# A change to a kernel

A Trainium2 kernel in raw Bass. Each change is traced through the code before it is run; then its result is given, and at the end why.

## The inputs

From the reference program:

~~~python
kernel_name = 'mk_vit_tower_d1_tok_img768_r4_cbe535'
~~~

The reference program's inputs, by name, type and shape:

~~~text
x: float32 [64, 3, 224, 224]
L0_tok_decode_weights: float32 [196, 192, 256]
L0_tok_decode_biases: float32 [196, 192]
L0_tok_merge_weights: float32 [196, 3]
L0_tok_merge_biases: float32 [196]
L0_attn_Wq: float32 [192, 768]
L0_attn_Wk: float32 [192, 768]
L0_attn_Wv: float32 [192, 384]
L0_attn_Wg: float32 [192, 384]
L0_attn_Wo: float32 [384, 192]
L0_attn_gn_weight: float32 [384]
L0_attn_gn_bias: float32 [384]
L0_ffn_switch_w: float32 [192, 8]
L0_ffn_switch_b: float32 [8]
L0_ffn_w1: float32 [8, 192, 768]
L0_ffn_b1: float32 [8, 768]
L0_ffn_w2: float32 [8, 768, 192]
L0_ffn_b2: float32 [8, 192]
~~~

## The kernel

This version passes the check below. Parts that the changes do not touch are left out, as marked.

~~~python
from contextlib import ExitStack
import numpy as np
import concourse.bass as bass
from concourse import mybir
ALU = mybir.AluOpType
ACT = mybir.ActivationFunctionType
AX = mybir.AxisListType
F32 = mybir.dt.float32
I32 = mybir.dt.int32
U32 = mybir.dt.uint32
BF16 = mybir.dt.bfloat16
B = 64
C = 3
N = 196
PD = 256
D = 192
H = 6
DQK = 128
DV = 64
E = 8
F = 768
HALF = N // 2
KC = PD // 128
DC = 96
ND = D // DC
NP = H // 2
NT = 2 * B
PAIRS = B // 2
TOKENS = B * N
CAP = int(1.25 * TOKENS / E)
EPS = 1e-5
RING = 7
# ... lines 33 to 38 stand in the diff
SLOTS = 4
NG += -NG % SLOTS
ROW = D + 4
EMPTY = 16384.0
PSTEPS = 28
ISTEPS = 14
TRIES = 2 * SLOTS - 1
PROUNDS = PSTEPS // TRIES
EARLY = PROUNDS + ISTEPS // TRIES
ROUNDS_OF_GROUPS = NG // SLOTS
FIXES = -(-EARLY * SLOTS // (ROUNDS_OF_GROUPS - EARLY))
assert FIXES <= SLOTS and FIXES * (ROUNDS_OF_GROUPS - EARLY) == EARLY * SLOTS
def constants():
    f = np.float32
    pos = np.arange(N, dtype=f)
    half = DQK // 2
    inv = (f(1.0) / f(10000.0) ** (np.arange(half, dtype=f) / f(half))).astype(f)
    angle = pos[:, None] * inv[None, :]
    zeta = (np.arange(half, dtype=f) + f(half)) / f(DQK)
    cos_t = np.zeros((128, 2, N), f)
    sin_t = np.zeros((128, 2, N), f)
    for k, sign in enumerate((1.0, -1.0)):
        decay = zeta[None, :] ** (f(sign) * pos[:, None] / f(512.0))
        c = (np.cos(angle) * decay).T.astype(f)
        s = (np.sin(angle) * decay).T.astype(f)
        cos_t[:, k] = np.concatenate([c, c])
        sin_t[:, k] = np.concatenate([-s, s])
    gam = np.array([1.0 - 2.0 ** (-(5 + h)) for h in range(H)], dtype=f)
    diff = pos[:, None] - pos[None, :]
    dm = gam[:, None, None] ** np.maximum(diff, 0)[None] * (diff >= 0).astype(f)[None]
    row = np.maximum(dm.sum(-1, keepdims=True), 1e-6)
    dm = (dm / np.sqrt(row) * DQK ** -0.5).astype(f)
    dmt = dm.transpose(2, 0, 1)
    mask = np.concatenate([dmt[:HALF], dmt[HALF:, :, HALF:]], axis=2)
    blk = np.zeros((128, 128), f)
    blk[:64, :64] = blk[64:, 64:] = 1.0 / 64
    steps = np.zeros((PSTEPS + ISTEPS,), f)
    steps[:PSTEPS] = 0.5 ** np.arange(1, PSTEPS + 1)
    steps[PSTEPS:] = 2.0 ** np.arange(ISTEPS - 1, -1, -1)
    tid = (np.arange(NT)[None, :] * HALF + np.arange(HALF)[:, None]).astype(f)
    NK = -(-TOKENS // G)
    fill = np.zeros((128, 2 * ROW), f)
    fill[:, ROW - 1] = fill[:, 2 * ROW - 1] = EMPTY
    regs = (np.arange(E) * REGION).astype(f)
    return {
        "c_cos": cos_t.reshape(128, -1), "c_sin": sin_t.reshape(128, -1),
        "c_mask": np.ascontiguousarray(mask).reshape(HALF, -1),
        "c_block": blk, "c_ident": np.eye(128, dtype=f),
        "c_before": np.triu(np.ones((HALF, HALF), f), 1),
        "c_steps": np.broadcast_to(steps, (HALF, PSTEPS + ISTEPS)).copy(),
        "c_tid": tid,
        "c_region": np.broadcast_to(regs, (HALF, E)).copy(),
        "c_expert": np.broadcast_to(np.tile(np.arange(E, dtype=f), 4), (HALF, 4 * E)).copy(),
        "c_fill": fill,
        "c_sizes": np.broadcast_to(np.arange(NK, dtype=f) * G, (E, NK)).reshape(1, -1).copy(),
        "c_upto": np.tril(np.ones((E, E), f)).reshape(1, -1),
        "c_group": np.arange(NG, dtype=f).reshape(1, -1),
    }
class Chain:
    def __init__(self, eng, sem):
        self.eng, self.sem, self.n, self.off = eng, sem, 0, None
    def now(self):
        return self.n if self.off is None else self.off + self.n
# ... lines 102 to 108 left out
    def link(self, ins, alone=None):
        self.n += 1
        ins.then_inc(self.sem, 1)
        wait = self.eng.wait_ge(self.sem, self.now())
        if alone is not None:
            wait.then_inc(alone, 1)
def later(r):
    return not isinstance(r, int) or r > 0
# ... lines 117 to 125 left out
def tokenize(nc, a, h_dram, bias_dram, xT):
    with ExitStack() as ctx:
        def sb(name, shape, dt=F32):
            return ctx.enter_context(nc.sbuf_tensor("tok_" + name, shape, dt))
        def sem(name):
            return ctx.enter_context(nc.semaphore(name))
# ... lines 132 to 145 left out
        ident = sb("ident", [128, 128])
# ... lines 147 to 151 left out
        banks = [ctx.enter_context(nc.psum_tensor(f"tok{i}", [128, 512], F32)) for i in range(8)]
# ... lines 153 to 157 left out
        h_out = [sem(f"tok_h_out{s}") for s in range(RING)]
# ... lines 159 to 165 left out
        block = ctx.enter_context(nc.Block())
        @block.sync
        def _(sp):
# ... lines 169 to 172 left out
            def load(j, s):
                sp.dma_start(patches[:, s], a["patches"][bass.ds(j, 1)].rearrange("o p x -> (o p) x")).then_inc(pair_in[s], 16)
            def load_bias(j, s):
                sp.dma_start(brow[:, s], bias_dram[bass.ds(j, 1)]).then_inc(brow_in[s], 16)
            def store(j, s):
                sp.dma_start(h_dram[bass.ds(j, 1)].rearrange("o u b f -> (o u b) f"), hs[:, s]).then_inc(h_out[s], 16)
            load(0, 0)
            sp.dma_start(ident[:], a["c_ident"]).then_inc(const_in, 16)
# ... lines 181 to 197 left out
            for s in range(RING):
                sp.wait_ge(h_out[s], 16 * ROUNDS)
# ... lines 200 to 204 left out
        def _(act):
            act.wait_ge(const_in, 32)
            act.wait_ge(setup, 2)
            def scale_first_channel(r, s):
                act.wait_ge(pair_in[s], r * 16 + 16)
                for u in range(2):
                    ins = act.activation(mix[:, s, u], pix[:, s, u, 0], ACT.Copy,
                                         scale=mwb[:, bass.ds(r * (RING * 2 * C) + (s * 2 + u) * C, 1)])
                ins.then_inc(scaled, 1)
            def copy_h(r, s):
                act.wait_ge(multiplied, r * RING + (s + 1))
                if later(r):
                    act.wait_ge(h_out[s], r * 16)
# ... lines 218 to 221 left out
            def copy_xt(r, s):
                act.wait_ge(turned, r * RING + (s + 1))
                for c in range(ND):
                    src = banks[TB[s]][0:DC, c * 128:(c + 1) * 128].rearrange("p (u b) -> p u b", u=2)
                    dst = xT.rearrange("p b c (u i) -> p c u b i", u=2)[:, c, :, :, bass.ds(r * RING + s, 1)]
                    ins = act.activation(dst.rearrange("p u b o -> p u (b o)"), src, ACT.Copy)
                ins.then_inc(xt_copied, 1)
            def step(r, s):
                scale_first_channel(r, s)
                if later(r) or s >= 1:
                    copy_h(*before(r, s, 1))
                if later(r) or s >= 2:
                    root(*before(r, s, 2))
                if later(r) or s >= 4:
# ... lines 236 to 248 left out
        def _(dve):
# ... lines 250 to 258 left out
            def merge_channels(r, s):
                dve.wait_ge(scaled, r * RING + (s + 1))
                for c in range(1, C):
                    for u in range(2):
                        ins = dve.scalar_tensor_tensor(
                            out=mix[:, s, u], in0=pix[:, s, u, c],
                            scalar=mwb[:, bass.ds(r * (RING * 2 * C) + (s * 2 + u) * C + c, 1)],
# ... lines 266 to 280 left out
            def step(r, s):
                merge_channels(r, s)
                if later(r) or s >= 1:
                    count(*before(r, s, 1))
                if later(r) or s >= 2:
# ... lines 286 to 297 left out
        def _(pe):
            pe.wait_ge(const_in, 32)
            pe.wait_ge(setup, 2)
            def product(r, s):
                pe.wait_ge(mixed, r * RING + (s + 1))
                if later(r) or s >= back(HB, s):
# ... lines 304 to 312 left out
            def turn(r, s):
                pe.wait_ge(normed, r * RING + (s + 1))
                if later(r) or s >= back(TB, s):
                    pe.wait_ge(xt_copied, r * RING + (s + 1 - back(TB, s)))
                for c in range(ND):
                    ins = pe.transpose(banks[TB[s]][0:DC, c * 128:(c + 1) * 128], xn[:, s, c * DC:(c + 1) * DC], ident[:])
                ins.then_inc(turned, 1)
            def step(r, s):
                product(r, s)
                if later(r) or s >= 3:
# ... lines 323 to 331 left out
class Plan:
    def __init__(self, ctx, nc, a):
        def sb(name, shape, dt=F32):
            return ctx.enter_context(nc.sbuf_tensor("plan_" + name, shape, dt))
# ... lines 336 to 353 left out
def plan_groups(dve, chain, plan, over, below, past, count, groups):
# ... lines 355 to 367 left out
    chain.link(dve.tensor_scalar(valid[:], g_e[:], float(E), float(G), ALU.is_lt, ALU.mult))
# ... lines 369 to 373 left out
def attend(nc, a, h_dram, z_dram, xT, prob, count, groups):
    with ExitStack() as ctx:
        def sb(name, shape, dt=F32):
            return ctx.enter_context(nc.sbuf_tensor("att_" + name, shape, dt))
        def sem(name):
            return ctx.enter_context(nc.semaphore(name))
        wq = sb("wq", [DC, ND, H * DQK])
        wk = sb("wk", [DC, ND, H * DQK])
        wv = sb("wv", [DC, ND, H * DV])
        wg = sb("wg", [DC, ND, H * DV])
# ... lines 384 to 386 left out
        sw = sb("sw", [DC, ND, E])
# ... lines 388 to 392 left out
        ident = sb("ident2", [128, 128])
        earlier = sb("earlier", [HALF, HALF])
        ones = sb("ones2", [HALF, HALF])
        tid = sb("tid", [HALF, NT])
        plan = Plan(ctx, nc, a)
        expert = sb("expert", [HALF, 4, E])
        x = sb("x", [DC, 2, ND, N])
# ... lines 400 to 417 left out
        xf = sb("xf", [HALF, 4, D])
        xfT = sb("xfT", [DC, 2, ND, N])
# ... lines 420 to 428 left out
        qk_bank = [ctx.enter_context(nc.psum_tensor(f"qk{i}", [128, 512], F32)) for i in range(3)]
        s_bank = [ctx.enter_context(nc.psum_tensor(f"s{i}", [128, 512], F32)) for i in range(2)]
        o_bank = ctx.enter_context(nc.psum_tensor("o_bank", [128, 512], F32))
        ma = ctx.enter_context(nc.psum_tensor("ma", [128, 512], F32))
        mb = ctx.enter_context(nc.psum_tensor("mb", [128, 512], F32))
        v_weights_in, qk_weights_in, weights_in = sem("v_weights_in"), sem("qk_weights_in"), sem("weights_in")
# ... lines 435 to 446 left out
        xf_ready, xf_turned, xfT_copied = sem("xf_ready"), sem("xf_turned"), sem("xfT_copied")
# ... lines 448 to 452 left out
        block = ctx.enter_context(nc.Block())
        qk_loads = [(wq, "Wq"), (wk, "Wk"), (cos_t, "c_cos"), (sin_t, "c_sin")]
        loads = [(wg, "Wg"), (wo, "Wo"), (gnw, "gn_w"), (gnb, "gn_b"),
                 (sw, "sw"), (swb, "sb"), (mask, "c_mask"),
                 (block64, "c_block"), (ident, "c_ident"), (earlier, "c_before"), (tid, "c_tid"),
# ... lines 458 to 461 left out
        def mark_empty(queue, experts_of_queue):
            queue.wait_ge(plan_in, 16 * len(plan.loads))
            queue.wait_ge(ends_ready, 1)
            for e in experts_of_queue:
                end = queue.value_load(plan.ends[0:1, e:e + 1], min_val=0, max_val=ZROWS - G)
                queue.dma_start(z_dram[bass.ds(end, G)].rearrange("(t p) f -> p t f", t=2), plan.fill[:]).then_inc(filled, 16)
        @block.sync
        def _(sp):
            def load_x(b, i):
                sp.dma_start(x[:, i], xT[:, bass.ds(b, 1)].rearrange("p o c n -> p (o c) n")).then_inc(x_in[i], 16)
            def load_residual(p):
                for i in range(2):
                    sp.dma_start(hres[:, i * 2:i * 2 + 2],
                                 h_dram[:, :, bass.ds(p * 2 + i, 1)].rearrange("q t i f -> q t (i f)")).then_inc(res_in, 16)
# ... lines 476 to 478 left out
            for k, (t, name) in enumerate(qk_loads + loads):
                dst = t[:] if len(t.shape) == 2 else t[:].rearrange("p x y -> p (x y)")
                src = a[name] if len(a[name].shape) == 2 else a[name].rearrange("p x y -> p (x y)")
                sp.dma_start(dst, src).then_inc(qk_weights_in if k < len(qk_loads) else weights_in, 16)
# ... lines 483 to 501 left out
        def _(pe):
            pe.wait_ge(v_weights_in, 16)
            def product(out, lhs, rhs):
                for c in range(ND):
                    ins = pe.matmul(out, lhs(c), rhs(c), start=(c == 0), stop=(c == ND - 1))
# ... lines 507 to 522 left out
            def project(p, i, n):
                b = p * 2 + i
                if later(b) or n >= 3:
# ... lines 526 to 532 left out
            def scores(p, i, hp):
                b = p * 2 + i
                pe.wait_ge(qk_rotated, b * 6 + (2 * hp + 2))
                for j in range(2):
                    h = 2 * hp + j
                    if later(b) or h >= 2:
# ... lines 539 to 543 left out
            def outputs(p, i, hp):
                b = p * 2 + i
                pe.wait_ge(s_decayed, b * 6 + (2 * hp + 2))
                if later(b) or hp >= 1:
                    pe.wait_ge(o_copied, b * 3 + hp)
                for j in range(2):
                    h = 2 * hp + j
                    at = slice(j * DV, (j + 1) * DV)
                    pe.matmul(o_bank[at, 0:N], v[:, i, 0, h * DV:(h + 1) * DV], sm[:, h, 0:N], start=True, stop=False)
                    ins = pe.matmul(o_bank[at, HALF:N], v[:, i, 1, h * DV:(h + 1) * DV], sm[:, h, N:N + HALF],
# ... lines 554 to 569 left out
            def turn(tail, i, *free):
# ... lines 571 to 573 left out
                for c in range(ND):
                    for t in range(2):
                        ins = pe.transpose(bank[0:DC, c * N + t * HALF:c * N + (t + 1) * HALF],
                                           xf[:, i * 2 + t, c * DC:(c + 1) * DC], ident[0:HALF, 0:HALF])
                ins.then_inc(xf_turned, 1)
            def logits(tail):
                pe.wait_ge(xfT_copied, tail * 2 + 2)
                for t in range(4):
                    for c in range(ND):
                        ins = pe.matmul(ma[0:HALF, t * E:(t + 1) * E],
                                        xfT[:, t // 2, c, t % 2 * HALF:(t % 2 + 1) * HALF], sw[:, c],
                                        start=(c == 0), stop=(c == ND - 1))
# ... lines 586 to 593 left out
            def finish(p, i, hp, what):
                if i == 1:
                    what(p, 0, hp)
                elif later(p):
                    what(p - 1, 1, hp)
            def first_image(p, par):
                b = p * 2
                tail, routing = later(p), later(p) and later(p - 1)
# ... lines 602 to 608 left out
                if not tail:
                    pe.wait_ge(weights_in, ALL_IN)
# ... lines 611 to 634 left out
            def second_image(p, par):
                b = p * 2 + 1
                tail, routing = later(p), later(p) and later(p - 1)
# ... lines 638 to 680 left out
        def _(act):
            def copy_outputs(p, par, i, hp):
                act.wait_ge(o_made, (p * 2 + i) * 3 + (hp + 1))
                if i == 0 and hp == 0 and later(p) and later(p - 1):
                    act.wait_ge(wo_made, (p - 1) * 2)
                act.activation(cc[:, par, i, hp], o_bank[:, 0:N], ACT.Copy).then_inc(o_copied, 1)
            def copy_xfT(tail, i):
                act.wait_ge(xf_turned, tail * 2 + (i + 1))
                act.activation(xfT[:, i].rearrange("p c n -> p (c n)"), (mb, ma)[i][0:DC, 0:ND * N],
                               ACT.Copy).then_inc(xfT_copied, 1)
# ... lines 691 to 693 left out
            def swap(b, n):
                act.wait_ge(qk_made, b * 6 + (n + 1))
                if later(b) or n >= 3:
# ... lines 697 to 705 left out
            def half_tanh(p, par, i, part):
                act.wait_ge(g_made, (p * 2 + i) * 2 + (part + 1))
                if later(p) and later(p - 1):
# ... lines 709 to 718 left out
            def finish(p, par, i, hp):
                if i == 1:
                    copy_outputs(p, par, 0, hp)
                elif later(p):
                    copy_outputs(p - 1, 1 - par, 1, hp)
            def image(p, par, i):
                b = p * 2 + i
                routing = i == 0 and later(p) and later(p - 1)
# ... lines 727 to 736 left out
                if i == 1 and later(p):
# ... lines 738 to 769 left out
        def _(pool):
            def rotate(b, n):
# ... lines 772 to 775 left out
                if later(b):
                    pool.wait_ge(s_made, b * 6 - (4 - n // 2 * 2))
                pool.tensor_tensor(rot[:, n], straight[:, n % 3], swapped[:, n % 3], ALU.add).then_inc(qk_rotated, 1)
            def dispatch(tail):
                pool.wait_ge(slots_ready, tail + 1).then_inc(alone, 1)
                for t in range(4):
                    pool.indirect_dma_start(z_dram, bass.IndirectOffsetOnAxis(ap=slot_i[:, t:t + 1], axis=0),
                                            row[:, t], None).then_inc(rows_out, 16)
            def pair(p):
                for n in range(2 * NP):
                    rotate(p * 2, n)
                if later(p) and later(p - 1):
# ... lines 788 to 799 left out
        def _(dve):
# ... lines 801 to 834 left out
            def straighten(p, i, n):
                b = p * 2 + i
                dve.wait_ge(qk_swapped, b * 6 + (n + 1))
                if later(b) or n >= 3:
# ... lines 839 to 841 left out
            def decay(p, i, hp):
                b = p * 2 + i
                for j in range(2):
                    h = 2 * hp + j
                    dve.wait_ge(s_made, b * 6 + (h + 1))
                    if later(b):
# ... lines 848 to 861 left out
            def add_residual(tail, i):
                if i == 0:
                    dve.wait_ge(res_in, tail * 32 + 32)
                    if later(tail):
                        dve.wait_ge(rows_out, tail * 64)
                dve.wait_ge(wo_made, tail * 2 + (i + 1))
                at = slice(i * 2, i * 2 + 2)
                dve.tensor_tensor(row[:, at, 0:D], (ma, mb)[i][0:HALF, 0:2 * D].rearrange("p (t f) -> p t f", t=2),
                                  hres[:, at], ALU.add).then_inc(res_added, 1)
# ... lines 871 to 878 left out
            def second_layernorm(tail):
# ... lines 880 to 883 left out
                for t in range(4):
                    ins = dve.tensor_scalar(xf[:, t], row[:, t, 0:D], lmv[:, t, 0:1], ly[:, t:t + 1],
# ... lines 886 to 894 left out
            def route_tokens(tail):
# ... lines 896 to 906 left out
                dve.tensor_tensor(prob.rearrange("p e t -> p t e")[:, bass.ds(tail * 4, 4), :], chosen[:, 0:4],
                                  row[:, :, D + 2:D + 3].broadcast_to(wide), ALU.mult)
                chain.link(dve.tensor_copy(row[:, :, D + 3], tid[:, bass.ds(tail * 4, 4)]))
# ... lines 910 to 918 left out
            def first_image(p, par):
                tail, routing = later(p), later(p) and later(p - 1)
# ... lines 921 to 924 left out
                else:
                    dve.wait_ge(weights_in, ALL_IN)
# ... lines 927 to 946 left out
            def second_image(p, par):
                tail = later(p)
                straighten(p, 1, 0)
                straighten(p, 1, 1)
                decay(p, 0, 2)
                gates(p, par, 1)
                if tail:
                    gate_outputs(p - 1, 1 - par)
                straighten(p, 1, 2)
                straighten(p, 1, 3)
                output_statistics(p, par, 0)
                if tail:
                    add_residual(p - 1, 0)
                decay(p, 1, 0)
                straighten(p, 1, 4)
                if tail:
                    add_residual(p - 1, 1)
                straighten(p, 1, 5)
                decay(p, 1, 1)
                if tail:
                    row_statistics(p - 1)
                    second_layernorm(p - 1)
            def pair(p, par):
                first_image(p, par)
                second_image(p, par)
            pair(0, 0)
            pair(1, 1)
            with dve.Fori(1, PAIRS // 2) as r:
                chain.enter(r - 1, PER_ROUND)
                for par in range(2):
                    pair(r * 2 + par, par)
            chain.leave(PAIRS // 2 - 1)
            decay(PAIRS - 1, 1, 2)
            shift_logits(PAIRS - 2)
            route_tokens(PAIRS - 2)
            output_statistics(PAIRS - 1, 1, 1)
            prepare_statistics()
            read_group_statistics(PAIRS - 1)
            scale_groupnorm(PAIRS - 1)
            place_tokens(PAIRS - 2)
            gate_outputs(PAIRS - 1, 1)
            for i in range(2):
                add_residual(PAIRS - 1, i)
            row_statistics(PAIRS - 1)
            second_layernorm(PAIRS - 1)
            shift_logits(PAIRS - 1)
            route_tokens(PAIRS - 1)
            place_tokens(PAIRS - 1)
            dve.memset(plan.ends[:, E:E + 1], E * REGION)
            dve.tensor_copy(plan.ends[:, 0:E], count[0:1]).then_inc(ends_ready, 1)
            dve.wait_ge(plan_in, 16 * len(plan.loads))
            scratch = [straight[0:1, i].rearrange("p j n -> p (j n)") for i in range(2)]
            scratch.append(swapped[0:1].rearrange("p i j n -> p (i j n)"))
            plan_groups(dve, chain, plan,
                        scratch[0][:, 0:E * plan.NK].rearrange("p (e k) -> p e k", e=E),
                        scratch[1][:, 0:E * E].rearrange("p (e k) -> p e k", e=E),
                        scratch[2][:, 0:NG * E].rearrange("p (g e) -> p g e", e=E), count, groups)
PER_ROUND = 96
def experts(nc, a, z_dram, limits_dram, prob, groups, out):
    with ExitStack() as ctx:
        def sb(name, shape, dt=F32):
            return ctx.enter_context(nc.sbuf_tensor("ffn_" + name, shape, dt))
        def sem(name):
# ... lines 1010 to 1023 stand in the diff
        y = sb("y", [128, S, T, D])
        token = sb("token", [128, S, T], U32)
        above = sb("above", [128, S, T])
        same = sb("same", [128, S, T])
        mine = sb("mine", [128, S, T])
        rest = sb("rest", [128, S, T])
        ident = sb("ident", [128, 128])
        fix_rows = sb("fix_rows", [128, FIXES, T, ROW])
        fix_lim = sb("fix_lim", [128, FIXES, 2])
        fix_kept = sb("fix_kept", [128, FIXES, T])
        fix_same = sb("fix_same", [128, FIXES, T])
        fix_xf = sb("fix_xf", [128, FIXES, T, D])
        fix_y = sb("fix_y", [128, FIXES, T, D])
        fix_token = sb("fix_token", [128, FIXES, T], U32)
        steps = sb("steps", [HALF, PSTEPS + ISTEPS])
        tid = sb("tid", [HALF, NT])
        ones = sb("ones", [HALF, HALF], BF16)
        hit = sb("hit", [HALF, E, NT], BF16)
        twos = sb("twos", [HALF, E, NT // 2], BF16)
        fours = sb("fours", [HALF, E, NT // 4], BF16)
        unlike = sb("unlike", [HALF, E, NT])
        late = sb("late", [HALF, E, NT])
        hits = sb("hits", [HALF, E])
        limit = sb("limit", [HALF, E, 2])
        trial = sb("trial", [HALF, E])
# ... lines 1049 to 1058 stand in the diff
        xf_made, xf_turned, xfT_copied = sem("ffn_xf_made"), sem("ffn_xf_turned"), sem("ffn_xfT_copied")
        h_made, h_active, o_made = sem("ffn_h_made"), sem("ffn_h_active"), sem("ffn_o_made")
        o_read, y_made = sem("ffn_o_read"), sem("ffn_y_made")
        y_out = [sem(f"ffn_y_out{s}") for s in range(S)]
        chain_sem, alone = sem("ffn_chain"), sem("ffn_alone")
        block = ctx.enter_context(nc.Block())
        lim_in = [sem(f"lim_in{s}") for s in range(S)]
        fix_in = [sem(f"fix_in{j}") for j in range(FIXES)]
        fix_out = [sem(f"fix_out{j}") for j in range(FIXES)]
        fix_made, tables_in, ones_made = sem("fix_made"), sem("search_tables_in"), sem("search_ones")
# ... lines 1069 to 1074 stand in the diff
        def _(sp):
            def load(g, s):
# ... lines 1077 to 1083 stand in the diff
            def load_limit(g, s):
                e = sp.value_load(groups[0:1, bass.ds(g, 1), 0], min_val=0, max_val=E - 1)
                sp.dma_start(lim[:, s], limits_dram[bass.ds(e, 1)].broadcast_to([128, 2])).then_inc(lim_in[s], 16)
            def load_fix(f, j):
                e = sp.value_load(groups[0:1, bass.ds(f, 1), 0], min_val=0, max_val=E - 1)
                r = sp.value_load(groups[0:1, bass.ds(f, 1), 1], min_val=0, max_val=ZROWS - G)
                sp.dma_start(fix_rows[:, j], z_dram[bass.ds(r, G)].rearrange("(t p) f -> p t f", p=128)).then_inc(fix_in[j], 16)
                sp.dma_start(fix_lim[:, j], limits_dram[bass.ds(e, 1)].broadcast_to([128, 2])).then_inc(fix_in[j], 16)
            def free_slot(i, s):
                sp.wait_ge(y_made, i * S + (s + 1 - S))
            load(0, 0)
            sp.dma_start(ident[:], a["c_ident"]).then_inc(ident_in, 16)
            sp.dma_start(steps[:], a["c_steps"]).then_inc(tables_in, 16)
            sp.dma_start(tid[:], a["c_tid"]).then_inc(tables_in, 16)
            for s in range(1, S):
                load(s, s)
            with sp.Fori(1, EARLY) as i:
                for s in range(S):
                    free_slot(i, s)
                    load(i * S + s, s)
            for s in range(S - 1):
                free_slot(EARLY, s)
                load(EARLY * S + s, s)
            sp.wait_ge(limits_ready, EARLY - PROUNDS)
            sp.dma_start(limits_dram.rearrange("e x -> (e x)").unsqueeze(0),
                         limit[0:1].rearrange("p e x -> p (e x)")).then_inc(limits_out, 16)
            sp.wait_ge(limits_out, 16)
            for s in range(S):
                load_limit(EARLY * S + s, s)
            free_slot(EARLY, S - 1)
            load(EARLY * S + S - 1, S - 1)
            for j in range(FIXES):
                load_fix(j, j)
            with sp.Fori(EARLY + 1, ROUNDS_OF_GROUPS) as i:
                for s in range(S):
                    free_slot(i, s)
                    load(i * S + s, s)
                    load_limit(i * S + s, s)
                    if s < FIXES:
                        sp.wait_ge(fix_made, i * FIXES + (s + 1 - (EARLY + 1) * FIXES))
                        load_fix(i * FIXES + (s - EARLY * FIXES), s)
        @block.vector
        def _(dve):
            chain = Chain(dve, chain_sem)
            wide = [HALF, E, NT]
            def normalize(i, s):
                dve.wait_ge(rows_in[s], i * 16 + 16)
                for t in range(T):
                    ins = dve.tensor_scalar(xf[:, s, t], rows[:, s, t, 0:D], rows[:, s, t, D:D + 1],
                                            rows[:, s, t, D + 1:D + 2], ALU.subtract, ALU.mult)
                ins.then_inc(xf_made, 1)
            def number_tokens(i, s):
                if later(i):
                    dve.wait_ge(y_out[s], i * (T * 16))
                return dve.tensor_copy(token[:, s], rows[:, s, :, D + 3])
            def weigh(i, s):
                p, number = rows[:, s, :, D + 2], rows[:, s, :, D + 3]
                dve.wait_ge(lim_in[s], i * 16 - (EARLY - 1) * 16)
                dve.tensor_scalar(above[:, s], p, lim[:, s, 0:1], None, ALU.is_gt)
                chain.link(dve.tensor_scalar(same[:, s], p, lim[:, s, 0:1], None, ALU.is_equal))
                chain.link(dve.scalar_tensor_tensor(out=same[:, s], in0=number, scalar=lim[:, s, 1:2], in1=same[:, s],
                                                    op0=ALU.is_le, op1=ALU.mult))
                chain.link(dve.tensor_tensor(above[:, s], above[:, s], same[:, s], ALU.add))
                chain.link(dve.tensor_tensor(mine[:, s], p, above[:, s], ALU.mult))
                chain.link(dve.tensor_tensor(rest[:, s], p, mine[:, s], ALU.subtract))
                for t in range(T):
                    ins = dve.scalar_tensor_tensor(out=base[:, s, t], in0=xf[:, s, t], scalar=rest[:, s, t:t + 1],
                                                   in1=rows[:, s, t, 0:D], op0=ALU.mult, op1=ALU.add)
                chain.link(ins)
            def combine(i, s, weight, rest):
                dve.wait_ge(o_made, group_of(i, s) + 1)
                src = o_bank[s % 2][:, 0:T * D].rearrange("p (t f) -> p t f", t=T)
                dve.tensor_tensor(made[:, s], src, b2[:, s].unsqueeze(1).broadcast_to([128, T, D]),
                                  ALU.add).then_inc(o_read, 1)
                dve.wait_ge(o_read, group_of(i, s) + 1)
                for t in range(T):
                    ins = dve.scalar_tensor_tensor(out=y[:, s, t], in0=made[:, s, t], scalar=weight(t),
                                                   in1=rest(t), op0=ALU.mult, op1=ALU.add)
# ... lines 1162 to 1171 left out
            def try_limit(k, phase):
                step = steps[:, bass.ds(k, 1)]
# ... lines 1174 to 1176 left out
            def sum_hits(n):
                dve.wait_ge(summed, n + 1)
                chain.link(dve.tensor_reduce(hits[:], total[0:HALF, 0:E * SPAN].rearrange("p (e k) -> p e k", e=E),
                                             AX.X, ALU.add))
            def judge(k, phase):
# ... lines 1182 to 1186 left out
                chain.link(dve.scalar_tensor_tensor(out=limit[:, :, phase], in0=good[:], scalar=steps[:, bass.ds(k, 1)],
# ... lines 1188 to 1200 left out
                combine(i, s, lambda t: rows[:, s, t, D + 2:D + 3], lambda t: rows[:, s, t, 0:D])
            def settle_ties():
                fold_hits(dve.tensor_tensor(hit[:], prob, limit[:, :, 0:1].broadcast_to(wide), ALU.is_gt))
                sum_hits(PSTEPS)
                chain.link(dve.tensor_scalar(short[:], hits[:], -1.0, float(CAP), ALU.mult, ALU.add))
                chain.link(dve.tensor_tensor(unlike[:], prob, limit[:, :, 0:1].broadcast_to(wide), ALU.not_equal))
                chain.link(dve.scalar_tensor_tensor(out=late[:], in0=unlike[:], scalar=2 * EMPTY,
                                                    in1=tid[:].unsqueeze(1).broadcast_to(wide), op0=ALU.mult, op1=ALU.add))
            def fix(i, j):
                dve.wait_ge(fix_in[j], i * 32 - (EARLY - 1) * 32)
                p, number = fix_rows[:, j, :, D + 2], fix_rows[:, j, :, D + 3]
                if not isinstance(i, int) or i > EARLY:
                    dve.wait_ge(fix_out[j], i * (T * 16) - EARLY * T * 16)
                for t in range(T):
                    dve.tensor_scalar(fix_xf[:, j, t], fix_rows[:, j, t, 0:D], fix_rows[:, j, t, D:D + 1],
                                      fix_rows[:, j, t, D + 1:D + 2], ALU.subtract, ALU.mult)
                dve.tensor_scalar(fix_kept[:, j], p, fix_lim[:, j, 0:1], None, ALU.is_gt)
                chain.link(dve.tensor_scalar(fix_same[:, j], p, fix_lim[:, j, 0:1], None, ALU.is_equal))
                chain.link(dve.scalar_tensor_tensor(out=fix_same[:, j], in0=number, scalar=fix_lim[:, j, 1:2],
                                                    in1=fix_same[:, j], op0=ALU.is_le, op1=ALU.mult))
                for t in range(T):
                    dve.scalar_tensor_tensor(out=fix_y[:, j, t], in0=fix_xf[:, j, t], scalar=fix_rows[:, j, t, D + 2:D + 3],
                                             in1=fix_rows[:, j, t, 0:D], op0=ALU.mult, op1=ALU.add)
                chain.link(dve.tensor_tensor(fix_kept[:, j], fix_kept[:, j], fix_same[:, j], ALU.add))
                chain.link(dve.scalar_tensor_tensor(out=fix_kept[:, j], in0=fix_kept[:, j], scalar=EMPTY, in1=number,
                                                    op0=ALU.mult, op1=ALU.add))
                dve.tensor_copy(fix_token[:, j], fix_kept[:, j]).then_inc(fix_made, 1)
            def late_group(i, s):
                number_tokens(i, s)
                normalize_next(i, s)
                weigh(i, s)
                if s < FIXES:
                    fix(i, s)
                combine(i, s, lambda t: mine[:, s, t:t + 1], lambda t: base[:, s, t])
            dve.memset(ones[:], 1.0).then_inc(ones_made, 1)
            chain.link(dve.memset(limit[:], 0.0))
            dve.wait_ge(tables_in, 32)
            normalize(0, 0)
            for s in range(S):
                early_group(0, s, 0)
            with dve.Fori(1, PROUNDS) as i:
                chain.enter(i - 1, 6 * TRIES)
                for s in range(S):
                    early_group(i, s, 0)
            chain.leave(PROUNDS - 1)
            settle_ties()
            with dve.Fori(PROUNDS, EARLY) as i:
                chain.enter(i - PROUNDS, 6 * TRIES)
                for s in range(S):
                    early_group(i, s, 1)
            chain.leave(EARLY - PROUNDS)
            for s in range(S):
                late_group(EARLY, s)
            with dve.Fori(EARLY + 1, LAST) as i:
                chain.enter(i - EARLY - 1, 6 * S + 4 * FIXES)
                for s in range(S):
                    late_group(i, s)
            chain.leave(LAST - EARLY - 1)
            for s in range(S):
                late_group(LAST, s)
        @block.tensor
        def _(pe):
# ... lines 1263 to 1285 stand in the diff
                    pe.wait_ge(o_read, group_of(i, s) - 1)
                for t in range(T):
                    for m in range(FM):
                        if t == 0:
                            pe.wait_ge(h_active, i * (S * FM) + (s * FM + m + 1))
                        ins = pe.matmul(o_bank[s % 2][:, t * D:(t + 1) * D], hid[:, s, m, t * 128:(t + 1) * 128],
                                        w2[:, s, m], start=(m == 0), stop=(m == FM - 1))
                ins.then_inc(o_made, 1)
            def count_hits(n):
                pe.wait_ge(counted, n + 1)
                spans = NT // 4 // SPAN
                for k in range(spans):
                    ins = pe.matmul(total[0:HALF, 0:E * SPAN], ones[:], fours[:, :, k * SPAN:(k + 1) * SPAN],
                                    start=(k == 0), stop=(k == spans - 1))
                ins.then_inc(summed, 1)
            def turn_next(i, s):
                if s + 1 < S:
                    turn(i, s + 1)
                elif not (isinstance(i, int) and i == LAST):
                    turn(i + 1, 0)
            def early_group(i, s, phase):
                up(i, s)
                turn_next(i, s)
                count_hits(i * TRIES + (2 * s + phase))
                down(i, s)
                if s + 1 < S:
                    count_hits(i * TRIES + (2 * s + 1 + phase))
            def late_group(i, s):
                up(i, s)
                turn_next(i, s)
                down(i, s)
            turn(0, 0)
            pe.wait_ge(ones_made, 1)
            for s in range(S):
                early_group(0, s, 0)
            with pe.Fori(1, PROUNDS) as i:
                for s in range(S):
                    early_group(i, s, 0)
            count_hits(PSTEPS)
            with pe.Fori(PROUNDS, EARLY) as i:
                for s in range(S):
                    early_group(i, s, 1)
            with pe.Fori(EARLY, LAST) as i:
                for s in range(S):
                    late_group(i, s)
            for s in range(S):
                late_group(LAST, s)
        @block.scalar
# ... lines 1334 to 1346 stand in the diff
                if s + 1 < S:
                    copy_x(i, s + 1)
                elif not isinstance(i, int) or i + 1 < NG // S:
                    copy_x(i + 1, 0)
            copy_x(0, 0)
            for s in range(S):
                group(0, s)
            with act.Fori(1, NG // S - 1) as i:
                for s in range(S):
                    group(i, s)
            for s in range(S):
                group(NG // S - 1, s)
        @block.gpsimd
        def _(pool):
            def scatter(i, s):
                pool.wait_ge(y_made, group_of(i, s) + 1).then_inc(alone, 1)
                for t in range(T):
                    pool.indirect_dma_start(out, bass.IndirectOffsetOnAxis(ap=token[:, s, t:t + 1], axis=0),
                                            y[:, s, t], None, bounds_check=TOKENS - 1,
                                            oob_is_err=False).then_inc(y_out[s], 16)
            def scatter_fix(i, j):
                pool.wait_ge(fix_made, i * FIXES + (j + 1 - EARLY * FIXES)).then_inc(alone, 1)
                for t in range(T):
                    pool.indirect_dma_start(out, bass.IndirectOffsetOnAxis(ap=fix_token[:, j, t:t + 1], axis=0),
                                            fix_y[:, j, t], None, bounds_check=TOKENS - 1,
                                            oob_is_err=False).then_inc(fix_out[j], 16)
            with pool.Fori(0, EARLY) as i:
                for s in range(S):
                    scatter(i, s)
            for s in range(S):
                pool.wait_ge(y_out[s], 16 * T * EARLY)
            with pool.Fori(EARLY, ROUNDS_OF_GROUPS) as i:
                for s in range(S):
                    if s < FIXES:
                        scatter_fix(i, s)
                    scatter(i, s)
            for s in range(S):
                pool.wait_ge(y_out[s], 16 * T * ROUNDS_OF_GROUPS)
            for j in range(FIXES):
                pool.wait_ge(fix_out[j], 16 * T * (ROUNDS_OF_GROUPS - EARLY))
def laid_out(inputs):
    x = np.asarray(inputs["x"])
    c = np.ascontiguousarray
    x = x.reshape(B, C, 14, 16, 14, 16).transpose(2, 4, 3, 5, 1, 0).reshape(2, HALF, KC, 128, C, B)
    w = np.asarray(inputs["L0_tok_decode_weights"]).reshape(2, HALF, D, KC, 128)
    mw = np.asarray(inputs["L0_tok_merge_weights"]).reshape(2, HALF, C).transpose(1, 0, 2)
    out = {
        "patches": np.concatenate([x.transpose(1, 3, 0, 4, 2, 5).reshape(HALF, 128, -1),
                                   w.transpose(1, 4, 0, 3, 2).reshape(HALF, 128, -1)], axis=2),
        "mw_b": np.broadcast_to(mw.reshape(1, -1), (128, HALF * 2 * C)).copy(),
        "mw_rows": c(mw),
        "dec_bias": c(np.asarray(inputs["L0_tok_decode_biases"]).reshape(2, HALF, D).transpose(1, 0, 2)),
        "merge_bias": c(np.asarray(inputs["L0_tok_merge_biases"]).reshape(2, HALF).T),
    }
    for n in ("Wq", "Wk", "Wv", "Wg"):
        out[n] = c(np.asarray(inputs["L0_attn_" + n]).reshape(ND, DC, -1).transpose(1, 0, 2))
    out["Wo"] = c(np.asarray(inputs["L0_attn_Wo"]).reshape(NP, 128, D).transpose(1, 0, 2))
    out["gn_w"] = c(np.asarray(inputs["L0_attn_gn_weight"]).reshape(NP, 128).T)
# ... lines 1405 to 1411 stand in the diff
    out.update(constants())
    return out
def build(nc, a, out):
    h_dram = nc.dram_tensor("h_rows", (HALF, 2, B, D), F32, kind="Internal").ap()
    bias_dram = nc.dram_tensor("bias_rows", (HALF, 2, D), F32, kind="Internal").ap()
    z_dram = nc.dram_tensor("dispatched", (ZROWS, ROW), F32, kind="Internal").ap()
    limits_dram = nc.dram_tensor("limits", (E, 2), F32, kind="Internal").ap()
    with ExitStack() as ctx:
        prob = ctx.enter_context(nc.sbuf_tensor("prob", [HALF, E, NT], F32))
        count = ctx.enter_context(nc.sbuf_tensor("count", [HALF, E], F32))
        groups = ctx.enter_context(nc.sbuf_tensor("groups", [1, NG, 2], I32))
        with nc.sbuf_tensor("xT", [DC, B, ND, N], F32) as xT:
            tokenize(nc, a, h_dram, bias_dram, xT[:])
            attend(nc, a, h_dram, z_dram, xT[:], prob[:], count, groups)
        experts(nc, a, z_dram, limits_dram, prob[:], groups, out.rearrange("b n f -> (b n) f"))
def kernel(**inputs):
    import concourse.bacc as bacc
    from concourse.bass_utils import run_bass_kernel_spmd
    nc = bacc.Bacc("TRN2", target_bir_lowering=False, num_devices=1)
    arrays, a = {}, {}
    for name, value in laid_out(inputs).items():
        arrays["in_" + name] = value
        a[name] = nc.dram_tensor("in_" + name, value.shape, F32, kind="ExternalInput").ap()
    out = nc.dram_tensor("out", (B, N, D), F32, kind="ExternalOutput").ap()
    build(nc, a, out)
    r = run_bass_kernel_spmd(nc, [arrays], core_ids=[0])
    return r.results[0]["out"]
~~~

## The check

Each version is built for the chip and then run in the instruction-level simulator with its race detector on. The run must end, and the outputs must be finite and agree with the reference within bounds. A version can fail by a data race, a semaphore race, a deadlock, NaN or inf, wrong values, a read of memory that it has not written, or a refusal by the build. The simulator fills memory that was never written with NaN and refuses most reads of bytes that still belong to an earlier tile.

## Change 1, to the kernel above

~~~diff
--- before.py
+++ after.py
@@ -33,6 +33,7 @@
 ROUNDS = HALF // RING
 G = 256
 FM = F // 128
+LOW = D - 128
 REGION = TOKENS + G
 ZROWS = E * REGION + G
 NG = (TOKENS + E * (G - 1)) // G
@@ -1010,14 +1011,14 @@
             return ctx.enter_context(nc.semaphore(name))
         T = G // 128
         S = SLOTS
-        w1 = sb("w1", [DC, S, ND, F])
+        w1 = sb("w1", [128, S, F + F // 2])
         w2 = sb("w2", [128, S, FM, D])
         b1 = sb("b1", [128, S, FM])
         b2 = sb("b2", [128, S, D])
         lim = sb("lim", [128, S, 2])
         rows = sb("rows", [128, S, T, ROW])
         xf = sb("xf", [128, S, T, D])
-        xfT = sb("xfT", [DC, S, ND, G])
+        xfT = sb("xfT", [128, S, 2, G])
         hid = sb("hid", [128, S, FM, G])
         base = sb("base", [128, S, T, D])
         made = sb("made", [128, S, T, D])
@@ -1049,10 +1050,10 @@
         good = sb("good", [HALF, E])
         short = sb("short", [HALF, E])
         SPAN = 16
+        h_bank = [ctx.enter_context(nc.psum_tensor(f"ffn_h{i}", [128, 512], F32)) for i in range(4)]
         total = ctx.enter_context(nc.psum_tensor("total", [128, 512], F32))
-        h_bank = [ctx.enter_context(nc.psum_tensor(f"ffn_h{i}", [128, 512], F32)) for i in range(3)]
         o_bank = [ctx.enter_context(nc.psum_tensor(f"ffn_o{i}", [128, 512], F32)) for i in range(2)]
-        x_bank = [ctx.enter_context(nc.psum_tensor(f"ffn_x{i}", [128, 512], F32)) for i in range(2)]
+        x_bank = ctx.enter_context(nc.psum_tensor("ffn_x", [128, 512], F32))
         ident_in = sem("ident_in")
         rows_in = [sem(f"ffn_rows_in{s}") for s in range(S)]
         weights_in = [sem(f"ffn_weights_in{s}") for s in range(S)]
@@ -1069,6 +1070,8 @@
         counted, summed, limits_ready, limits_out = sem("counted"), sem("summed"), sem("limits_ready"), sem("limits_out")
         WEIGHTS_IN = 4 * 16
         LAST = ROUNDS_OF_GROUPS - 1
+        def h_out(m):
+            return h_bank[m if m < 2 else 2 + m % 2][:, m // 4 * G:(m // 4 + 1) * G]
         def group_of(i, s):
             return i * S + s
         @block.sync
@@ -1077,7 +1080,7 @@
                 e = sp.value_load(groups[0:1, bass.ds(g, 1), 0], min_val=0, max_val=E - 1)
                 r = sp.value_load(groups[0:1, bass.ds(g, 1), 1], min_val=0, max_val=ZROWS - G)
                 sp.dma_start(rows[:, s], z_dram[bass.ds(r, G)].rearrange("(t p) f -> p t f", p=128)).then_inc(rows_in[s], 16)
-                sp.dma_start(w1[:, s], a["w1"][bass.ds(e, 1)].rearrange("o p c f -> (o p) c f")).then_inc(weights_in[s], 16)
+                sp.dma_start(w1[:, s], a["w1"][bass.ds(e, 1)].rearrange("o p f -> (o p) f")).then_inc(weights_in[s], 16)
                 sp.dma_start(w2[:, s], a["w2"][bass.ds(e, 1)].rearrange("o p m f -> (o p) m f")).then_inc(weights_in[s], 16)
                 sp.dma_start(b1[:, s], a["b1"][bass.ds(e, 1)].rearrange("o p m -> (o p) m")).then_inc(weights_in[s], 16)
                 sp.dma_start(b2[:, s], a["b2"][bass.ds(e, 1)].rearrange("o p f -> (o p) f")).then_inc(weights_in[s], 16)
@@ -1263,23 +1266,26 @@
             pe.wait_ge(ident_in, 16)
             def turn(i, s):
                 pe.wait_ge(xf_made, group_of(i, s) + 1)
-                if later(i) or s >= 2:
-                    pe.wait_ge(xfT_copied, group_of(i, s) - 1)
-                for c in range(ND):
-                    for t in range(T):
-                        ins = pe.transpose(x_bank[s % 2][0:DC, c * G + t * 128:c * G + (t + 1) * 128],
-                                           xf[:, s, t, c * DC:(c + 1) * DC], ident[:])
+                if later(i) or s:
+                    pe.wait_ge(xfT_copied, group_of(i, s))
+                for t in range(T):
+                    for c in range(2):
+                        ins = pe.transpose(x_bank[:, c * G + t * 128:c * G + (t + 1) * 128],
+                                           xf[:, s, t, c * LOW:c * LOW + 128], ident[:])
                 ins.then_inc(xf_turned, 1)
             def up(i, s):
                 pe.wait_ge(weights_in[s], i * WEIGHTS_IN + WEIGHTS_IN)
                 pe.wait_ge(xfT_copied, group_of(i, s) + 1)
                 for m in range(FM):
-                    if (later(i) or s) and m % 2 == 0:
-                        pe.wait_ge(h_active, i * (S * FM) + (s - 1) * FM + (m + 2))
-                    for c in range(ND):
-                        ins = pe.matmul(h_bank[m // 2][:, m % 2 * G:(m % 2 + 1) * G], w1[:, s, c, m * 128:(m + 1) * 128],
-                                        xfT[:, s, c], start=(c == 0), stop=(c == ND - 1))
-                    if m % 2:
+                    if (later(i) or s) and m < 4:
+                        pe.wait_ge(h_active, i * (S * FM) + (s - 1) * FM + (m + 1 if m < 2 else m + 3))
+                    pe.matmul(h_out(m), w1[:, s, m * 128:(m + 1) * 128], xfT[:, s, 1 - m % 2], start=(m < 4),
+                              stop=False, skip_group_check=True)
+                for m in range(FM):
+                    at = slice(m % 2 * LOW, (m % 2 + 1) * LOW)
+                    ins = pe.matmul(h_out(m), w1[at, s, F + m // 2 * 128:F + (m // 2 + 1) * 128], xfT[at, s, m % 2],
+                                    start=False, stop=True, skip_group_check=True)
+                    if m in (1, FM - 1):
                         ins.then_inc(h_made, 1)
             def down(i, s):
                 if later(i) or s >= 2:
@@ -1334,13 +1340,13 @@
         def _(act):
             def copy_x(i, s):
                 act.wait_ge(xf_turned, group_of(i, s) + 1)
-                act.activation(xfT[:, s].rearrange("p c g -> p (c g)"), x_bank[s % 2][0:DC, 0:ND * G],
+                act.activation(xfT[:, s].rearrange("p c g -> p (c g)"), x_bank[:, 0:2 * G],
                                ACT.Copy).then_inc(xfT_copied, 1)
             def gelu(i, s):
                 for m in range(FM):
-                    if m % 2 == 0:
-                        act.wait_ge(h_made, i * (S * FM // 2) + s * (FM // 2) + (m // 2 + 1))
-                    act.activation(hid[:, s, m], h_bank[m // 2][:, m % 2 * G:(m % 2 + 1) * G], ACT.Gelu,
+                    if m in (0, 2):
+                        act.wait_ge(h_made, i * (S * 2) + (s * 2 + m // 2 + 1))
+                    act.activation(hid[:, s, m], h_out(m), ACT.Gelu,
                                    bias=b1[:, s, m:m + 1]).then_inc(h_active, 1)
             def group(i, s):
                 gelu(i, s)
@@ -1405,7 +1411,10 @@
     out["gn_b"] = c(np.asarray(inputs["L0_attn_gn_bias"]).reshape(NP, 128).T)
     out["sw"] = c(np.asarray(inputs["L0_ffn_switch_w"]).reshape(ND, DC, E).transpose(1, 0, 2))
     out["sb"] = np.broadcast_to(np.tile(np.asarray(inputs["L0_ffn_switch_b"]), 4), (HALF, 4 * E)).copy()
-    out["w1"] = c(np.asarray(inputs["L0_ffn_w1"]).reshape(E, ND, DC, F).transpose(0, 2, 1, 3))
+    w1 = np.asarray(inputs["L0_ffn_w1"]).reshape(E, D, FM, 128)
+    full = [w1[:, :128, m] if m % 2 else w1[:, LOW:, m] for m in range(FM)]
+    rest = [np.concatenate([w1[:, :LOW, m], w1[:, 128:, m + 1]], axis=1) for m in range(0, FM, 2)]
+    out["w1"] = np.concatenate(full + rest, axis=2)
     out["w2"] = c(np.asarray(inputs["L0_ffn_w2"]).reshape(E, FM, 128, D).transpose(0, 2, 1, 3))
     out["b1"] = c(np.asarray(inputs["L0_ffn_b1"]).reshape(E, FM, 128).transpose(0, 2, 1))
     out["b2"] = np.broadcast_to(np.asarray(inputs["L0_ffn_b2"])[:, None, :], (E, 128, D)).copy()
~~~

### Trace

1. The hunks in order.
 - `LOW = D - 128` = 64.
 - SBUF: `w1` goes from [96, 4, 2, 768] to [128, 4, 1152]; `xfT` goes from [96, 4, 2, 256] to [128, 4, 2, 256].
 - PSUM: `h_bank` goes from 3 to 4 banks and `x_bank` from 2 to 1.
 - New `h_out(m)` chooses bank and columns.
 - The `w1` load uses a three-dimensional DRAM array.
 - `turn`: four 128x128 transposes and a new wait on `xfT_copied`.
 - `up`: two passes over m, with `h_active` waits only for m < 4 and `h_made` increments at m = 1 and 5.
 - ACT: `copy_x` takes 128 partitions; `gelu` waits at m = 0 and 2.
 - Host: `w1` packed as `full + rest`.

2. Space. `w1` falls from 4·1536·4 = 24576 to 4·1152·4 = 18432 bytes per partition. `xfT` stays at 4·512·4 = 8192. PSUM is 4 + 1 + 2 + 1 = 8 banks, which exactly fills the eight 2 KiB banks.

3. Host packing. `w1` is (E, 192, 6, 128). `full[m]` is rows 0:128 for odd m and rows 64:192 for even m, each (E, 128, 128). `rest` for m = 0, 2, 4 stacks rows 0:64 of m over rows 128:192 of m+1, also (E, 128, 128). Joining on axis 2 gives 6·128 + 3·128 = 1152 columns, so `"o p f -> (o p) f"` yields [128, 1152], matching `w1[:, s]`. Every byte is written before use, because `up` still waits for `WEIGHTS_IN`, and the load still makes four increments of 16.

4. Do the features of weights and activations match? `turn` writes block c from `xf[:, s, t, c * LOW:c * LOW + 128]`: block 0 holds features 0:128, block 1 holds 64:192.
 - Pass one uses `xfT[:, s, 1 - m % 2]`: m = 0 takes block 1 (64:192) against rows 64:192; m = 1 takes block 0 against rows 0:128.
 - Pass two, m = 0: partitions 0:64 of block 0, features 0:64, against the upper half of `rest[0]`.
 - Pass two, m = 1: partitions 64:128 of block 1, features 128:192, against the lower half of `rest[0]`, which was taken from m+1 = 1.
 - m = 5: column block F + 2·128, lower half, from w1 block 5.
 Each m sums all 192 features once, so the contraction is complete.

5. The banks. `h_out(0)` is bank 0 columns 0:256, m = 1 bank 1, m = 2 bank 2 columns 0:256, m = 3 bank 3 columns 0:256, m = 4 bank 2 columns 256:512, m = 5 bank 3 columns 256:512. The regions are disjoint and each matmul stays inside one bank.

6. Does `start=(m < 4)` lose a partial sum, or make m = 4 add to old data? The Trainium skill, PSUM page, says the first flag clears the bits of the whole 2 KiB bank in the written quadrants, and a matmul without it overwrites where a bit is clear. In bank 2, m = 2 starts, clearing 0:512 and then setting 0:256. Next m = 4, without start, finds 256:512 clear and overwrites. Pass two has `start=False` everywhere and finds all bits set, so it adds. On the next group m = 2 clears the bank again, so m = 4 overwrites again. Bank 3 behaves alike on all 128 partitions. `skip_group_check=True` stands on all of them for the interleaved groups.

7. Row tiles. Pass two contracts over 64 rows at start partition 0 or 64; both operands share `at`, a legal position. The PSUM page warns that two row tiles must not write one bank at the same time. Even m sits on rows 0:64 and writes banks 0, 2, 2; odd m sits on rows 64:128 and writes banks 1, 3, 3. Neighbours 3 and 4 write banks 3 and 2; 4 and 5 write 2 and 3. The two tiles never share a bank. Between the passes, full-height m = 5 writes bank 3 and is followed by m = 0 in bank 0; a full-height matmul uses both tiles' rows, so it cannot run beside either of them.

8. `h_made`. Increments per group are at m = 1 and m = 5 of pass two. For group (0, 0), `gelu` waits for 1 then 2; for (0, 3), 7 then 8; for (1, 0), 1·8 + 1 = 9. Does the increment on m = 1 cover m = 0 in the other row tile? The TensorE page says matmuls end in program order even across tiles, so a single later increment covers it. After value 1 ACT reads only banks 0 and 1, while PE writes only banks 2 and 3. After value 2 all six are complete.

9. `h_active` for reuse. For (0, 1): m = 0 waits 1, m = 1 waits 2, m = 2 waits 5, m = 3 waits 6. Bank 2's last reader is gelu index 4, count 5; bank 3's is index 5, count 6. The unguarded m = 4 and 5 follow those waits on the same queue. For (1, 0) the values are 24 − 6 + 1 = 19, then 20, 23, 24, the preceding group's six readers ending at 24. The last round follows the same formula. `down` has also already waited for all six of the preceding group before this `up`.

10. Single `x_bank`. `turn(0, 0)` has no wait and no earlier reader. `turn(0, 1)` waits for 1, the copy of group 0; `turn(1, 0)` waits for 4. So each overwrite follows the only reader. The output, `[:, c * G + t * 128 ...]`, covers 0:512 over c and t, precisely what `copy_x` reads as `x_bank[:, 0:2 * G]`. Transpose operands are 128x128 fp32 with the full `ident`, loaded before the `ident_in` wait passes.

11. Can the single bank deadlock? PE runs `up(g)`, `turn(g+1)`, `down(g)`. `up(g)` needs copy g; `turn(g+1)` needs the same copy, already met. ACT runs `gelu(g)`, released by `up(g)`, then `copy_x(g+1)`, released by `turn(g+1)`. `up(g+1)` then needs copy g+1. `down(g)` needs only `gelu(g)` and `o_read`. The chain advances without a cycle.

12. Is `xfT[:, s]` overwritten while still being read? `copy_x(1, 0)` waits for `xf_turned` from `turn(1, 0)`, queued after `up(0, 0)` with both passes; in-order completion covers those reads. `xf` timing keeps `xf_made`; the body of `normalize_next` is left out, but the turn's place on PE is unchanged.

13. Names. `h_out` inside `experts` is separate from the semaphore list in `tokenize`; `rest` in `laid_out` is local to the host.

14. Weighing. No fault was found. The riskiest new access is the start-less m = 4 into columns 256:512 of bank 2; m = 2's `start=(m < 4)` earlier on the same queue clears those bits first. A builder objection to row-tiled fp32 operands is the residual doubt. The forecast is a pass.

Verdict before the run: it passes the check (chance of passing: 90 in 100).

### Result

The version passed the check. It also gave the right result on a Trainium2 chip.

## Why change 1 passed

A near version failed with a data race:

~~~text
PsumBankConflict: PSUM bank conflict (core 0): Activation READ(ffn_h0) and the earlier PE WRITE(ffn_h0) both use PSUM bank 0, partitions 0-31, and nothing orders them: the earlier instruction is PE instruction #5597 and engine Activation is only synchronized with PE instructions through #5596.
Prior Instruction I-7287 :  PE Matmult out=[dt.float32@ffn_h0_set+256:[[512, 128], [1, 256]]] in=[dt.float32@ffn_xfT_set:[[2048, 64], [1, 256]], dt.float32@ffn_w1_set+896:[[4608, 64], [1, 128]]] start_tensor_calc=False stop_tensor_calc=True tile_size=(64, 128) tile_position=(0, 0) 
[cut]
~~~

From that version to this one (the hunks that bear on the fault; 3 others are left out):

~~~diff
--- before.py
+++ after.py
@@ -1072,5 +1072,5 @@
         LAST = ROUNDS_OF_GROUPS - 1
         def h_out(m):
-            return h_bank[m // 4 * 2 + m % 2][:, m // 2 % 2 * G:(m // 2 % 2 + 1) * G]
+            return h_bank[m if m < 2 else 2 + m % 2][:, m // 4 * G:(m // 4 + 1) * G]
         def group_of(i, s):
             return i * S + s
@@ -1286,5 +1286,5 @@
                     ins = pe.matmul(h_out(m), w1[at, s, F + m // 2 * 128:F + (m // 2 + 1) * 128], xfT[at, s, m % 2],
                                     start=False, stop=True, skip_group_check=True)
-                    if m % 2:
+                    if m in (1, FM - 1):
                         ins.then_inc(h_made, 1)
             def down(i, s):
@@ -1341,10 +1341,10 @@
             def copy_x(i, s):
                 act.wait_ge(xf_turned, group_of(i, s) + 1)
-                act.activation(xfT[:, s].rearrange("p c g -> p (c g)"), x_bank[s % 2][:, 0:2 * G],
+                act.activation(xfT[:, s].rearrange("p c g -> p (c g)"), x_bank[:, 0:2 * G],
                                ACT.Copy).then_inc(xfT_copied, 1)
             def gelu(i, s):
                 for m in range(FM):
-                    if m % 2 == 0:
-                        act.wait_ge(h_made, i * (S * FM // 2) + s * (FM // 2) + (m // 2 + 1))
+                    if m in (0, 2):
+                        act.wait_ge(h_made, i * (S * 2) + (s * 2 + m // 2 + 1))
                     act.activation(hid[:, s, m], h_out(m), ACT.Gelu,
                                    bias=b1[:, s, m:m + 1]).then_inc(h_active, 1)
~~~

The easiest place to break is the handover after m = 1 in the second pass. PE continues with m = 2 to 5 while ACT starts `gelu`, and one `h_bank` holds two column halves.

What keeps it right is `return h_bank[m if m < 2 else 2 + m % 2]...` together with `if m in (1, FM - 1):`. The first `h_made` releases only banks 0 and 1, which PE has finished. Banks 2 and 3 are released only after m = 5.

The near version used `m // 4 * 2 + m % 2`, so m = 0 and m = 2 shared bank 0, and it incremented at `if m % 2:`. Its message shows a PE write to ffn_h0 at +256 with weights at +896 = 768 + 128 and 64 rows at tile position (0, 0). That is m = 2 of the second pass, PE instruction #5597. ACT was synchronized only through #5596, the matmul before it, m = 1. The ACT read of ffn_h0 is likely `gelu` at m = 0, as the cut message does not print its columns.

The deciding rule is on the Trainium skill's PSUM page and in the message: PE and ACT must be ordered per bank and 32-partition quadrant, even for disjoint columns.

The trace in hindsight. The forecast was right. Step 8 decided it: "After value 1 ACT reads only banks 0 and 1, while PE writes only banks 2 and 3". Step 9 adds the reuse waits, recounted as 1, 2, 5, 6 and then 19, 20, 23, 24. 

The run settles the step 14 doubt about a builder objection to row-tiled fp32 operands. It also bears out step 6 on the start-less m = 4, the risk the trace ranked highest. The near version's failure shows that the handover in step 8 was the sharper risk.

Steps 11 and 12 rested partly on left-out lines, `normalize_next` among them.

To carry over. When matmul outputs are regrouped into PSUM banks with an early release to ACT, list for each semaphore value the banks that the reader may touch and the banks PE still has to write. Disjoint columns of one bank are not enough.
